# A change to a kernel

A Trainium2 kernel in raw Bass. Each change is traced through the code before it is run; then its result is given, and at the end why.

## The inputs

From the reference program:

~~~python
kernel_name = 'mk_seq_postln_d2_jaxref_r4_42e2cf'
~~~

The reference program's inputs, by name, type and shape:

~~~text
L0_attn_x: float32 [2, 1024, 512]
L0_attn_wq: float32 [512, 512]
L0_attn_wk: float32 [512, 128]
L0_attn_wv: float32 [512, 128]
L0_attn_wo: float32 [512, 512]
L0_ffn_w_fc: float32 [2048, 512]
L0_ffn_w_proj: float32 [512, 2048]
L1_attn_Wqk: float32 [512, 512]
L1_attn_bqk: float32 [512]
L1_attn_Wv: float32 [512, 512]
L1_attn_bv: float32 [512]
L1_attn_Wu: float32 [512, 512]
L1_attn_bu: float32 [512]
L1_attn_Wo: float32 [512, 512]
L1_attn_bo: float32 [512]
L1_attn_ln_g: float32 [512]
L1_attn_ln_b: float32 [512]
L1_ffn_gate_w: float32 [16, 512]
L1_ffn_w_gate_up: float32 [16, 512, 704]
L1_ffn_w_down: float32 [16, 352, 512]
L1_ffn_shared_gate_up: float32 [512, 1408]
L1_ffn_shared_down: float32 [704, 512]
~~~

## The kernel

This version passes the check below. Parts that the changes do not touch are left out, as marked.

~~~python
from contextlib import ExitStack
import numpy as np
import concourse.bass as bass
from concourse import mybir
P = 128
D = 512
KC = D // P
B, N = 2, 1024
NT = B * N // P
TB = N // P
HQ, HKV, HD = 32, 8, 16
GQ = HQ // HKV
KV = HKV * HD
FF = 4 * D
HL = 16
DL = D // HL
NE, TOPK, FE = 16, 2, 352
# ... lines 18 to 21 left out
STEPS = -(-(B * N * TOPK // GS + NE - 1) // LANES)
NG = LANES * STEPS
# ... lines 24 to 28 left out
F32, F16, BF16 = mybir.dt.float32, mybir.dt.float16, mybir.dt.bfloat16
# ... lines 30 to 36 left out
        for l, fn in stages:
# ... lines 38 to 53 left out
def unrolled(n, stages):
    for s in range(n + max(lag for lag, _ in stages)):
        for lag, fn in stages:
            if 0 <= s - lag < n:
                fn(s - lag)
def after(eng, sem, count):
    if not isinstance(count, int) or count > 0:
        eng.wait_ge(sem, count)
class Phase:
    def __init__(self, nc, name):
        self.nc, self.name = nc, name
        self.ctx, self.sem_ctx, self.held = ExitStack(), ExitStack(), []
# ... lines 66 to 81 left out
    def sb(self, name, shape, dt):
        return self.ctx.enter_context(self.nc.sbuf_tensor(f"{self.name}_{name}", shape, dt))
    def ps(self, name, shape, dt):
        return self.ctx.enter_context(self.nc.psum_tensor(f"{self.name}_{name}", shape, dt))
    def sem(self, name):
        self.held.append(self.sem_ctx.enter_context(self.nc.semaphore(f"{self.name}_{name}")))
        return self.held[-1]
    def sems(self, names):
        return [self.sem(n) for n in names.split()]
# ... lines 91 to 93 left out
    last = None
# ... lines 95 to 98 left out
def transpose_parts(pe, out, parts, m):
    for part in range(2):
# ... lines 101 to 106 stand in the diff
        w_o = f.sb("w_o", [P, KC, D], F32)
        consts_in, wa_in, wo_in, first_in = f.sems("consts_in wa_in wo_in first_in")
        ident_done, hi_done, lo_done = f.sems("ident_done hi_done lo_done")
        rows = d["L0_attn_x"].rearrange("b (t p) n -> p (b t) n", p=P)
        with f.block() as block:
# ... lines 112 to 137 left out
            def _(dve):
# ... lines 139 to 142 left out
                dve.scalar_tensor_tensor(m.wo_l[:, :, :], w_o[:, :, :], WS, m.wo_h[:, :, :],
                                         ALU.mult, ALU.subtract).then_inc(lo_done, 1)
CHUNK = 2 * D
CHUNKS = D * FF // (P * CHUNK)
FIRST_UNIT = 3
def ternary_rows(d, w, c):
    if w == 0:
        return d["L0_ffn_w_fc"].rearrange("(c n p) k -> c p n k", n=2, p=P)[c]
# ... lines 151 to 158 stand in the diff
    with Phase(nc, f"qkv{b}") as f:
        x2 = [f.sb(f"x2{u}", [P, 2, D], F16) for u in range(2)]
        xT = [f.sb(f"xT{u}", [P, 2, KC, P], F16) for u in range(2)]
# ... lines 162 to 171 left out
        xh_done, xl_done, xt_done, xt_evac, proj_done, v_done = f.sems(
# ... lines 173 to 176 left out
        part = f.sb("part", [P, CHUNKS], F32)
        total = f.sb("total", [P, 1], F32)
        raw = m.wprojT[:, :, :].rearrange("p k n -> p (k n)").bitcast(F32).rearrange("p (u k) -> p u k", k=CHUNK)
        raw_in = [f.sem(f"raw_in{u}") for u in range(4)]
        abs_done, sum_done, tot_done = f.sems("abs_done sum_done tot_done")
        with f.block() as block:
# ... lines 183 to 192 left out
                def xt(t, u):
                    pe.wait_ge(xl_done, t + 1)
                    after(pe, xt_evac, t - 1)
                    transpose_parts(pe, ps_xt[u], x2[u], m).then_inc(xt_done, 1)
                def proj(t, u):
                    pe.wait_ge(xt_evac, t + 1)
                    after(pe, rope_done, t)
                    after(pe, v_done, t)
                    for at, size, out in ((0, D, ps_qkv[:, 0:D]), (D, KV, ps_qkv[:, D:D + KV]), (D + KV, KV, ps_v[:, 0:KV])):
                        last = products(pe, out, lambda k: xT[u][:, 0, k, :],
                                        lambda k: xT[u][:, 1, k, :], lambda k: m.wqkv_h[:, k, at:at + size],
                                        lambda k: m.wqkv_l[:, k, at:at + size], KC)
                    last.then_inc(proj_done, 1)
# ... lines 206 to 245 left out
            def _(dve):
# ... lines 247 to 272 left out
                def qlo(t, u):
# ... lines 274 to 276 left out
                def evac(t, u):
                    dve.wait_ge(tr_done, t + 1)
                    dve.tensor_copy(KT[:, :, bass.ds(t * P, P)], ps_k[:, :, :]).then_inc(kevac, 1)
                def threshold(t, u):
                    if t == TB - 1:
                        dve.wait_ge(sum_done, 1)
                        dve.tensor_reduce(total[:, :], ps_v[:, 0:CHUNKS], AX.X, ALU.add).then_inc(tot_done, 1)
                        dve.wait_ge(tot_done, 1)
                        dve.tensor_scalar(m.gamma[:, b:b + 1], total[:, :], 1.0 / (D * FF), None, ALU.mult)
                        dve.tensor_scalar(m.thr[:, 0, b:b + 1], total[:, :], 0.5 / (D * FF), 0.5e-6, ALU.mult, ALU.add)
                        dve.tensor_scalar(m.thr[:, 1, b:b + 1], total[:, :], -0.5 / (D * FF), -0.5e-6, ALU.mult, ALU.add)
                def size(t, u):
# ... lines 289 to 295 stand in the diff
                def xlo(t, u):
                    pool.wait_ge(xh_done, t + 1)
                    after(pool, xt_done, t - 1)
                    pool.tensor_tensor(x2[u][:, 1, :], m.X[:, t + b * TB, :], x2[u][:, 0, :],
                                       ALU.subtract).then_inc(xl_done, 1)
# ... lines 301 to 326 left out
        self.s_stats, self.s_mv, self.s_var, self.s_rstd, self.s_used = f.sems(
            f"{name}_stats {name}_mv {name}_var {name}_rstd {name}_used")
# ... lines 329 to 345 left out
def score_pairs(qt, jg):
    chunks = []
# ... lines 348 to 353 left out
UNITS = [(qt, jg) for qt in range(TB) for jg in range(2)]
QUADS = [(x, kt) for x, (qt, _) in enumerate(UNITS) for kt in range(qt + 1)]
TWO_CHUNKS = [sum(1 for qt, _ in UNITS[:x + 1] if qt >= 4) for x in range(len(UNITS))]
# ... lines 357 to 363 stand in the diff
    mode = None
# ... lines 365 to 382 stand in the diff
            ready.append((max(slot[ring % 2], o_end[nc_]), 1, "c"))
        if ns < len(scores):
            ready.append((slot[ring % 2], 2, "s"))
# ... lines 386 to 389 left out
        if nv < 2 * len(QUADS) and 2 * (nv // 2) + 1 < nt:
            x, kt = QUADS[nv // 2]
            when = exp_end[4 * (nv // 2) + 2 + nv % 2]
            if kt == 0 and nv % 2 == 0 and x:
# ... lines 394 to 408 stand in the diff
                out.append(("n", nn))
                dve = max(dve, residual_end[nn] + ROOT) + NORM
                nn += 1
            residual_end[nw] = dve = max(dve, pe + FILL) + RESIDUAL
            out.append(("w", nw))
            nw, mode = nw + 1, "full"
        if kind == "s":
# ... lines 416 to 420 left out
            out.append(("s", ring, x, qt, c, at, per, n))
            ring, ns, mode = ring + 1, ns + 1, "row"
            if ns == len(scores) or scores[ns][0] != x:
# ... lines 424 to 429 stand in the diff
            slot[ring % 2] = sums_end[nc_] = dve
            out.append(("c", ring, nc_))
            ring, nc_, mode = ring + 1, nc_ + 1, "full"
        if kind == "t":
# ... lines 434 to 441 left out
            nt, mode = nt + 1, "row"
        if kind == "v":
# ... lines 444 to 450 left out
            nv, mode = nv + 1, "column"
    out.append(("n", TB - 1))
    return out
# ... lines 454 to 459 stand in the diff
    with Phase(nc, f"attn{b}") as f:
        prob = [f.sb(f"prob{u}", [P, 2, 2, 256], F32) for u in range(4)]
        oT = [f.sb(f"oT{u}", [P, GQ, P], F32) for u in range(2)]
        mx = [f.sb(f"mx{u}", [P, 2, 2, 8], F32) for u in range(2)]
        top = [f.sb(f"top{u}", [P, 32], F16) for u in range(2)]
# ... lines 465 to 488 stand in the diff
                for kind, *a in ORDER:
                    if kind == "s":
# ... lines 491 to 538 left out
                    if kind == "c":
                        r, x = a
                        after(pe, ring_free, r - 1)
                        pe.wait_ge(o_evac, x + 1)
# ... lines 543 to 555 stand in the diff
                        after(pe, r_done, t)
                        products(pe, ps_y, lambda k: wT[t % 2][:, 0, k, :], lambda k: wT[t % 2][:, 1, k, :],
                                 lambda k: m.wo_h[:, k, :], lambda k: m.wo_l[:, k, :], KC).then_inc(y_done, 1)
            @block.scalar
            def _(act):
                for kind, *a in ORDER:
# ... lines 562 to 568 left out
                    if kind == "v":
                        x, kt = QUADS[a[0] // 2]
                        if kt < UNITS[x][0] or a[0] % 2 == 0:
                            continue
# ... lines 573 to 583 stand in the diff
                    dve.memset(top[u][:, :], 0.0).then_inc(clear_done, 1)
                dve.wait_ge(clear_done, 2)
                for kind, *a in ORDER:
                    if kind == "s":
                        r, x, qt, c, at, per, n = a
                        dve.wait_ge(ring_done, r + 1)
# ... lines 590 to 593 left out
                    if kind == "m":
                        x, = a
                        dve.wait_ge(ring_free, drained)
                        rows = top[x % 2][:, 0:16].rearrange("p (e a) -> p e a", e=2)
# ... lines 598 to 604 left out
                    if kind == "c":
# ... lines 606 to 616 left out
                                                     over[:, par, :, :, None].to_broadcast([P, 2, 4, HD]), ALU.mult)
# ... lines 618 to 626 stand in the diff
                        dve.scalar_tensor_tensor(r_[t % 2][:, :], ps_y, 1.0 / WS, m.X[:, t + b * TB, :],
                                                 ALU.mult, ALU.add).then_inc(r_done, 1)
                        dve.wait_ge(r_done, t + 1)
                        ln.statistics(dve, r_[t % 2][:, None, :], t, t % 2)
                    if kind == "n":
                        t, = a
                        ln.normalize(dve, m.X[:, t + b * TB, :], r_[t % 2][:, :], t, t % 2)
            @block.gpsimd
# ... lines 635 to 679 stand in the diff
        self.g = [f.sb(f"{name}_g{u}", [P, 1], F32) for u in range(2)]
        self.limit = [f.sb(f"{name}_limit{u}", [P, 2], F32) for u in range(2)]
        self.s_max, self.s_limit, self.s_clipped = f.sems(f"{name}_max {name}_limit {name}_clipped")
    def apply(self, dve, x, t, u):
# ... lines 684 to 689 left out
        dve.tensor_scalar(x, x, self.limit[u][:, 0:1], self.limit[u][:, 1:2], ALU.min,
                          ALU.max).then_inc(self.s_clipped, 1)
def ternary_ffn(nc, m, d):
    NB = FF // D
# ... lines 694 to 710 stand in the diff
        ln_x = LayerNorm(f, m, "lnx", 1e-6)
        sums = [f.sb(f"sums{u}", [P, NB], F32) for u in range(2)]
        whole = [f.sb(f"whole{u}", [P, 1], F32) for u in range(2)]
        spread = [f.sb(f"spread{u}", [P, 1], F32) for u in range(2)]
        var = [f.sb(f"var{u}", [P, 1], F32) for u in range(2)]
# ... lines 716 to 755 stand in the diff
                            for part in range(2):
# ... lines 757 to 772 stand in the diff
                    def fn(t):
                        for n in banks:
                            act.wait_ge(fc_done, t * NB + n + 1)
                            act.activation(h[t % 2][:, n, :], ps_fc[n][:, :], ACT.Gelu, scale=m.gamma[:, 0:1],
                                           accum_out=sums[t % 2][:, n:n + 1]).then_inc(gelu_done, 1)
                    return fn
# ... lines 779 to 797 stand in the diff
                    act.activation(hn[u][:, :], h[u][:, :, :].rearrange("p n k -> p (n k)"), ACT.Identity,
                                   scale=rstd[u][:, :], bias=shift[u][:, :]).then_inc(hn_done, 1)
                def next_high(t):
# ... lines 801 to 822 stand in the diff
                    after(dve, shift_done, t - 1)
                    dve.tensor_reduce(whole[u][:, :], sums[u][:, :], AX.X, ALU.add).then_inc(whole_done, 1)
                    dve.wait_ge(whole_done, t + 1)
                    dve.tensor_scalar(back[u][:, :], whole[u][:, :], -1.0 / FF, None, ALU.mult).then_inc(back_done, 1)
                def h_var(t):
                    u = t % 2
                    dve.wait_ge(square_done, t + 1)
                    dve.tensor_scalar(var[u][:, :], spread[u][:, :], 1.0 / FF, 1e-6, ALU.mult, ALU.add).then_inc(var_done, 1)
# ... lines 831 to 844 stand in the diff
                    ln_r.statistics(dve, r[u][:, None, :], t, u)
                def norm(t):
                    ln_r.normalize(dve, m.X[:, t, :], r[t % 2][:, :], t, t % 2)
                def next_low(t):
                    i, k = divmod(t, KC)
# ... lines 850 to 856 stand in the diff
                    u = t % 2
                    after(pool, hn_done, t - 1)
                    pool.wait_ge(var_done, t + 1)
                    pool.tensor_tensor(rstd[u][:, :], var[u][:, :], m.minus_half[:, :], ALU.pow).then_inc(rstd_done, 1)
                    pool.wait_ge(back_done, t + 1)
                    pool.wait_ge(rstd_done, t + 1)
                    pool.tensor_tensor(shift[u][:, :], back[u][:, :], rstd[u][:, :], ALU.mult).then_inc(shift_done, 1)
# ... lines 864 to 870 left out
        self.m, self.d, self.ring, self.first = m, d, ring, first * PIECES
        self.kept, self.count = count * PIECES, (count + shared) * PIECES
        self.raw = [f.sb(f"sp_raw{u}", [P, 2 * FE], F32) for u in range(ring)]
        self.parts = [f.sb(f"sp_parts{u}", [P, 2 * 2 * FE], F16) for u in range(ring)]
        self.raw_in = [f.sem(f"sp_raw_in{u}") for u in range(ring)]
# ... lines 876 to 883 left out
        _, k, kd, rows, width = self.piece(i)
# ... lines 885 to 889 left out
    def load(self, sp, i):
        e, k, kd, rows, width = self.piece(i)
        after(sp, self.lo_done, i - self.ring + 1)
        raw = self.raw[i % self.ring][0:rows, 0:width]
        sem = self.raw_in[i % self.ring]
        if kd is None and i < self.kept:
            sp.dma_start(raw, self.d["L1_ffn_w_gate_up"][e, k * P:(k + 1) * P, :]).then_inc(sem, 16)
        elif kd is None:
            both = self.d["L1_ffn_shared_gate_up"].rearrange("d (n x) -> d n x", n=2)
            sp.dma_start(raw.rearrange("p (n f) -> p n f", n=2), both[k * P:(k + 1) * P, :, 0:FE]).then_inc(sem, 16)
        elif i < self.kept:
            sp.dma_start(raw, self.d["L1_ffn_w_down"][e, kd * P:kd * P + rows, :]).then_inc(sem, 16)
        else:
            sp.dma_start(raw, self.d["L1_ffn_shared_down"][kd * P:kd * P + rows, :]).then_inc(sem, 16)
# ... lines 904 to 922 left out
        u, turn = i % self.ring, i // self.ring
        _, _, _, rows, width = self.piece(i)
# ... lines 925 to 929 left out
        _, _, _, rows, width = self.piece(i)
# ... lines 931 to 947 left out
        x2 = [f.sb(f"x2{u}", [P, 2, D], F16) for u in range(2)]
        xT = [f.sb(f"xT{u}", [P, 2, KC, P], F16) for u in range(2)]
# ... lines 950 to 959 left out
        xh_done, xl_done, xt_done, xt_evac, z_done, e_done, tanh_done, relu_done, k1_done = f.sems(
            "xh_done xl_done xt_done xt_evac z_done e_done tanh_done relu_done k1_done")
# ... lines 962 to 977 left out
                def xt(t):
                    u = t % 2
                    pe.wait_ge(xl_done, t + 1)
                    after(pe, xt_evac, t - 1)
                    transpose_parts(pe, ps_x[u], x2[u], m).then_inc(xt_done, 1)
# ... lines 983 to 1107 left out
        wT = [f.sb(f"wT{u}", [P, 2, KC, P], F16) for u in range(2)]
        r = [f.sb(f"r{u}", [P, D], F32) for u in range(2)]
        x2 = [f.sb(f"x2{u}", [P, 2, D], F16) for u in range(2)]
# ... lines 1111 to 1114 left out
        ps_y = [f.ps(f"ps_y{u}", [P, D], F32) for u in range(2)]
# ... lines 1116 to 1118 left out
        ln_r = LayerNorm(f, m, "lnr", 1e-5)
        q_done, n1_done, n2_done, w_done, wh_done, wl_done, wt_done, wt_evac, y_done, r_done = f.sems(
            "q_done n1_done n2_done w_done wh_done wl_done wt_done wt_evac y_done r_done")
        gate_in, g_done, gh_done, gl_done, xh_done, xl_done, xt_done, xt_evac, l_done, l_evac = f.sems(
            "gate_in g_done gh_done gl_done xh_done xl_done xt_done xt_evac l_done l_evac")
# ... lines 1124 to 1167 left out
                def xt(t):
                    pe.wait_ge(xl_done, t + 1)
                    after(pe, xt_evac, t)
                    transpose_parts(pe, ps_x, x2[t % 2], m).then_inc(xt_done, 1)
# ... lines 1172 to 1266 left out
        self.h2 = [f.sb(f"h2{u}", [P, 2, FE], F16) for u in range(2)]
        self.hT = [f.sb(f"hT{u}", [P, 2, 3, P], F16) for u in range(2)]
        self.ps_g = [[f.ps(f"ps_g{u}{n}", [P, FE], F32) for n in range(2)] for u in range(2)]
        self.ps_h = f.ps("ps_h", [P, 2, 3, P], F16)
        self.ps_y = [f.ps(f"ps_y{u}", [P, D], F32) for u in range(banks)]
        self.g_done, self.th_done, self.a_done, self.h_done, self.hh_done, self.hl_done = f.sems(
            "g_done th_done a_done h_done hh_done hl_done")
        self.ht_done, self.ht_evac, self.y_done, self.acc_done = f.sems("ht_done ht_evac y_done acc_done")
# ... lines 1275 to 1281 left out
    def turn(self, pe, t):
        pe.wait_ge(self.hl_done, t + 1)
        after(pe, self.ht_evac, t)
        for part in range(2):
            for k, (at, size) in enumerate(FCH):
                last = pe.transpose(self.ps_h[0:size, part, k, :], self.h2[t % 2][:, part, at:at + size], self.m.ident16[:, :])
        last.then_inc(self.ht_done, 1)
# ... lines 1289 to 1292 left out
        for k, (_, size) in enumerate(FCH):
# ... lines 1294 to 1400 left out
    NB = 2 * NT
# ... lines 1402 to 1418 left out
        rows = f.sb("rows", [STEPS, P], F32)
# ... lines 1420 to 1431 left out
        before = ps_pre[:, :].rearrange("p (b e) -> p b e", e=NE)
# ... lines 1433 to 1583 left out
        xT = [f.sb(f"xT{u}", [P, 2, KC, P], F16) for u in range(2)]
        th = [f.sb(f"th{u}", [P, FE], F32) for u in range(2)]
        hid = [f.sb(f"hid{u}", [P, FE], F32) for u in range(2)]
        h2 = [f.sb(f"h2{u}", [P, 2, FE], F16) for u in range(2)]
        hT = [f.sb(f"hT{u}", [P, 2, 3, P], F16) for u in range(2)]
# ... lines 1589 to 1591 left out
        ps_y = [f.ps(f"ps_y{u}", [P, D], F32) for u in range(2)]
# ... lines 1593 to 1595 left out
        hh_done, hl_done, ht_done, ht_evac, y_done, y_evac = f.sems("hh_done hl_done ht_done ht_evac y_done y_evac")
# ... lines 1597 to 1635 left out
                def xt(t):
                    u = t % 2
                    pe.wait_ge(x_in[u], 16 * (t // 2 + 1))
                    after(pe, xt_evac, t)
                    for part in range(2):
                        for k in range(KC):
                            last = pe.transpose(ps_x[:, part, k, :], xg[u][:, part * D + k * P:part * D + (k + 1) * P],
                                                m.ident16[:, :])
                    last.then_inc(xt_done, 1)
# ... lines 1645 to 1690 left out
                def hhi(t):
                    u = t % 2
                    act.wait_ge(h_done, t + 1)
                    after(act, ht_done, t - 1)
                    act.activation(h2[u][:, 0, :], hid[u][:, :], ACT.Copy).then_inc(hh_done, 1)
# ... lines 1696 to 1726 left out
                def hlo(t):
                    u = t % 2
                    dve.wait_ge(hh_done, t + 1)
                    after(dve, ht_done, t - 1)
                    dve.tensor_tensor(h2[u][:, 1, :], hid[u][:, :], h2[u][:, 0, :], ALU.subtract).then_inc(hl_done, 1)
# ... lines 1732 to 1748 left out
        def sb(name, shape, dt):
            return ctx.enter_context(nc.sbuf_tensor(name, shape, dt))
# ... lines 1751 to 1761 left out
        def sb(name, shape, dt):
            return ctx.enter_context(nc.sbuf_tensor(name, shape, dt))
# ... lines 1764 to 1777 left out
        m.slot = sb("slot", [P, 2 * NT], U32)
# ... lines 1779 to 1800 left out
def build(nc, d, out):
    m = Memory()
    with ExitStack() as ctx:
        def sb(name, shape, dt):
            return ctx.enter_context(nc.sbuf_tensor(name, shape, dt))
        m.X = sb("X", [P, NT, D], F32)
        m.consts = sb("consts", [P, TABLES + 32], F32)
        m.ident = m.consts[:, 0:P]
        m.masks = m.consts[:, P:4 * P].rearrange("p (a k) -> p a k", a=3)
        m.rope = m.consts[:, 4 * P:4 * P + 2 * TB * HD].rearrange("p (a t d) -> p a t d", a=2, d=HD)
        m.select = m.consts[:, TABLES:TABLES + 32]
        m.ones = sb("ones", [P, P], F32)
        m.ident16 = sb("ident16", [P, P], F16)
        m.identb = sb("identb", [P, P], BF16)
        m.masks16 = sb("masks16", [P, 3, P], BF16)
        m.minus_half = sb("minus_half", [P, 1], F32)
# ... lines 1817 to 1822 stand in the diff
        m.ws_g = m.arena[:, 0:size_g].rearrange("p (c k n f) -> p c k n f", c=2, k=KC, n=2)
        m.ws_d = m.arena[:, size_g:size_g + size_d].rearrange("p (c k n) -> p c k n", c=2, k=3)
        with ExitStack() as layer0:
            def l0(name, shape, dt):
                return layer0.enter_context(nc.sbuf_tensor(name, shape, dt))
            m.wfcT = l0("wfcT", [P, KC, FF], F16)
            m.wprojT = l0("wprojT", [P, FF // P, D], F16)
            with ExitStack() as attn:
                def la(name, shape, dt):
                    return attn.enter_context(nc.sbuf_tensor(name, shape, dt))
# ... lines 1833 to 1837 left out
                with nc.sbuf_tensor("O", [P, TB, D], F32) as m.O:
                    QT = m.arena[:, :].rearrange("p (h n) -> p h n", n=N)
                    with nc.sbuf_tensor("KT", [P, HKV, N], F16) as KT, \
                            nc.sbuf_tensor("V", [P, TB, HKV, 32], F32) as V:
# ... lines 1842 to 1858 left out
    rows, cols = np.arange(P)[:, None], np.arange(P)[None, :]
# ... lines 1860 to 1874 left out
    for (at, size), values in zip(_small_tables(), small):
# ... lines 1876 to 1895 left out
~~~

## The check

Each version is built for the chip and then run in the instruction-level simulator with its race detector on. The run must end, and the outputs must be finite and agree with the reference within bounds. A version can fail by a data race, a semaphore race, a deadlock, NaN or inf, wrong values, a read of memory that it has not written, or a refusal by the build. The simulator fills memory that was never written with NaN and refuses most reads of bytes that still belong to an earlier tile. The race detector takes semaphore waits and drains, with what follows from them, as order. Queue order serves between TensorE's matmuls and transposes, except in the row-tile case below; on another engine it does not order a compute instruction's write after an earlier compute instruction's read, whatever the distance. It also counts as data races, when nothing orders them, two engines on one PSUM bank and 32-partition quadrant, reads included; two matmuls from different row tiles of one tiling mode into one bank and quadrant; and two Pool instructions in which different Q7 cores both read or both write the same 16 partitions, the cores being counted from each operand's start partition. A wait on an engine's compute instruction covers its earlier compute instructions. Most reads of SBUF or PSUM bytes last written under another tensor's name are refused, padding included.

## Change 1, to the kernel above

~~~diff
--- before.py
+++ after.py
@@ -101,6 +101,10 @@
         for k in range(out.shape[2]):
             last = pe.transpose(out[:, part, k, :], parts[:, part, k * P:(k + 1) * P], m.ident16[:, :])
     return last
+def turn_rows(pe, out, rows, m):
+    for k in range(out.shape[1]):
+        last = pe.transpose(out[:, k, :], rows[:, k * P:(k + 1) * P], m.ident)
+    return last
 def load_and_prepare(nc, m, d):
     with Phase(nc, "prep") as f:
         w_qkv = f.sb("w_qkv", [P, KC, D + 2 * KV], F32)
@@ -151,8 +155,8 @@
     return d["L0_ffn_w_proj"].rearrange("(n p) (h k) -> n p h k", p=P, h=2)[c // 2, :, c % 2:c % 2 + 1, :]
 def ternary_columns(m, w, c):
     if w == 0:
-        return [m.wfcT[:, :, (2 * c + n) * P:(2 * c + n + 1) * P] for n in range(2)]
-    return [m.wprojT[:, 8 * (c % 2):8 * (c % 2) + 8, (c // 2) * P:(c // 2 + 1) * P]]
+        return m.wfcT[:, :, 2 * c * P:2 * (c + 1) * P].rearrange("p k (n r) -> p n k r", n=2)
+    return m.wprojT[:, 8 * (c % 2):8 * (c % 2) + 8, (c // 2) * P:(c // 2 + 1) * P].rearrange("p (n k) r -> p n k r", n=2)
 def project_qkv(nc, m, d, b, QT, KT, V):
     HB = HQ + 2 * HKV
     of = lambda fn: (lambda t: fn(t, t % 2))
@@ -289,7 +293,7 @@
                     dve.wait_ge(raw_in[t % 4], 16 * (t // 4 + 1))
                     dve.tensor_reduce(part[:, t:t + 1], raw[:, t % 4, :], AX.X, ALU.add,
                                       apply_absolute_value=True).then_inc(abs_done, 1)
-                unrolled(TB, [(1, of(xevac)), (2, of(rope)), (2, of(qlo)), (3, of(evac)), (1, of(size)), (3, of(threshold))])
+                unrolled(TB, [(1, of(xevac)), (2, of(rope)), (1, of(size)), (2, of(qlo)), (3, of(evac)), (3, of(threshold))])
             @block.gpsimd
             def _(pool):
                 pool.wait_ge(init_done, 3)
@@ -357,7 +361,7 @@
 def attention_order():
     PAIR, MASK, KEYS, VALUES, TURN, SWITCH, FILL = 0.22, 0.053, 0.24, 0.5, 0.45, 0.1, 0.17
     EXP, SUMS, ROWS, LANDING = 0.62, 0.9, 0.5, 2.4
-    CAST, LOW, TURNS, COPY, PRODUCT, RESIDUAL, ROOT, NORM = 0.63, 1.2, 0.45, 0.7, 2.6, 1.8, 0.7, 0.6
+    CAST, TURNS, COPY, PRODUCT, RESIDUAL, ROOT, NORM = 0.63, 0.45, 0.7, 2.6, 1.8, 0.7, 0.6
     scores = [(x, pair) for x, u in enumerate(UNITS) for pair in score_pairs(*u)]
     out = []
     pe = dve = act = 0.0
@@ -365,18 +369,21 @@
     slot = [0.0, 0.0]
     bank = [0.0, 0.0, 0.0]
     rows_in, exp_end, v_end, o_end, sums_end = {}, {}, {}, {}, {}
-    low_end, copy_end, residual_end = {}, {}, {}
-    ns = nt = nv = nc_ = ring = nh = nx = nw = nn = 0
+    copy_end, residual_end, piece_end = {}, {}, {}
+    COMPARE, PIECE_IN = 7.9, 3.0
+    pool, met, turned = 0.0, {}, {}
+    ns = nt = nv = nc_ = ring = nx = nw = nn = ny = 0
     last = [max(q for q, (y, _) in enumerate(QUADS) if y == x) for x in range(len(UNITS))]
-    while ns < len(scores) or nt < 2 * len(QUADS) or nv < 2 * len(QUADS) or nc_ < len(UNITS) or nw < TB:
+    while ns < len(scores) or nt < 2 * len(QUADS) or nv < 2 * len(QUADS) or nc_ < len(UNITS) or nw < TB or ny < CHUNKS:
+        done = len(piece_end)
+        if done < CHUNKS and min(done + 1, CHUNKS - 1) + FIRST_UNIT in met and (done < 2 or done - 2 in turned):
+            piece_end[done] = pool = max(pool, met[min(done + 1, CHUNKS - 1) + FIRST_UNIT],
+                                       met[done + FIRST_UNIT] + PIECE_IN, turned.get(done - 2, 0.0)) + COMPARE
         ready = []
-        if ns == len(scores) and nh < TB and nh < nx + 2 and sums_end.get(2 * nh + 1, 1e9) <= max(pe, act):
-            act = max(act, sums_end[2 * nh + 1]) + CAST
-            low_end[nh] = act + LOW
-            out.append(("h", nh))
-            nh += 1
-        if nx < nh and nx < nw + 2:
-            ready.append((max(low_end[nx], copy_end.get(nx - 1, 0.0)), 1.5, "x"))
+        if ny in piece_end:
+            ready.append((max(slot[ring % 2], piece_end[ny]), 1.4, "y"))
+        if ns == len(scores) and nx < TB and nx < nw + 2 and 2 * nx + 1 in sums_end:
+            ready.append((max(sums_end[2 * nx + 1], copy_end.get(nx - 1, 0.0)), 1.5, "x"))
         if nw < nx:
             ready.append((max(copy_end[nw], residual_end.get(nw - 1, 0.0)), 1.2, "w"))
         if nc_ in o_end:
@@ -394,15 +401,18 @@
                 when = max(when, o_end.get(x - 1, 1e9))
             if nv % 2 == 0 or nv // 2 < last[x] or x < 2 or x - 2 in sums_end:
                 ready.append((when, 3, "v"))
-        if not ready:
-            pe = max(pe, sums_end[2 * nh + 1])
-            continue
         when, _, kind = min((max(w, pe), p, k) for w, p, k in ready)
         if kind == "x":
             pe = when + TURNS + SWITCH * (mode != "full")
-            copy_end[nx] = dve = max(dve, pe + FILL) + COPY
+            act = max(act, pe + FILL) + CAST
+            copy_end[nx] = dve = max(dve, act) + COPY
             out.append(("x", nx))
             nx, mode = nx + 1, "full"
+        if kind == "y":
+            pe = when + TURNS + SWITCH * (mode != "full")
+            slot[ring % 2] = turned[ny] = dve = max(dve, pe + FILL) + COPY
+            out.append(("y", ring, ny))
+            ring, ny, mode = ring + 1, ny + 1, "full"
         if kind == "w":
             pe = when + PRODUCT + SWITCH * (mode != "full")
             if nn < nw:
@@ -424,6 +434,7 @@
                 out.append(("m", x))
                 dve += ROWS
                 rows_in[x] = dve + LANDING
+                met[x] = dve
         if kind == "c":
             pe = when + TURN + SWITCH
             dve = max(dve, pe + FILL) + SUMS
@@ -454,6 +465,7 @@
 def attend(nc, m, d, b, QT, KT, V):
     ORDER = attention_order()
     summed = {e[2]: e[1] + 1 for e in ORDER if e[0] == "c"}
+    pieced = {e[2]: e[1] + 1 for e in ORDER if e[0] == "y"}
     scored = max(e[1] + 1 for e in ORDER if e[0] == "s")
     mask_q = m.masks16[:, 0, :][:, None, :]
     mask_k = m.masks16[:, 1, :][:, None, :]
@@ -465,24 +477,20 @@
         mT = [f.sb(f"mT{u}", [P, 32], F16) for u in range(2)]
         rec = [f.sb(f"rec{u}", [P, 16], F32) for u in range(2)]
         ps_s = f.ps("ps_s", [P, 4, 512], F32)
-        ps_ot = ps_s[:, 1, :].bitcast(F16).rearrange("p (a k c) -> p a k c", a=2, k=KC)
+        ps_ot = ps_s[:, 1, :].rearrange("p (k c) -> p k c", k=KC)
         ps_t = f.ps("ps_t", [P, 3, 2, 256], F32)
         ps_o = f.ps("ps_o", [P, 512], F32)
         ring_done, ring_free, clear_done, top_done, mt_done = f.sems("ring_done ring_free clear_done top_done mt_done")
         mt_in = [f.sem(f"mt_in{u}") for u in range(2)]
         t_done, exp_done, v_done, o_evac, rec_done = f.sems("t_done exp_done v_done o_evac rec_done")
-        o2 = [f.sb(f"o2{u}", [P, 2, D], F16) for u in range(2)]
         wT = [f.sb(f"wT{u}", [P, 2, KC, P], F16) for u in range(2)]
         r_ = [f.sb(f"r{u}", [P, D], F32) for u in range(2)]
         ps_y = ps_s[:, 3, :]
-        oh_done, ol_done, ot_done, ot_evac, y_done, r_done = f.sems("oh_done ol_done ot_done ot_evac y_done r_done")
+        oh_done, ot_done, ot_evac, y_done, r_done = f.sems("oh_done ot_done ot_evac y_done r_done")
         ln = LayerNorm(f, m, "ln", 1e-5)
         raw = [f.sb(f"raw{u}", [P, CHUNK], F32) for u in range(2)]
         tern = [f.sb(f"tern{u}", [P, CHUNK], F16) for u in range(2)]
-        raw_in = [f.sem(f"raw_in{u}") for u in range(2)]
-        turned = [f.sem(f"turned{u}") for u in range(2)]
         neg_done, tern_done = f.sems("neg_done tern_done")
-        turns = len(ternary_columns(m, b, 0))
         with f.block() as block:
             @block.tensor
             def _(pe):
@@ -543,13 +551,19 @@
                         for slot in range(GQ):
                             last = pe.transpose(ps_s[:, 2 * (r % 2), slot * P:(slot + 1) * P], oT[x % 2][:, slot, :], m.ident)
                         last.then_inc(ring_done, 1)
+                    if kind == "y":
+                        r, c = a
+                        after(pe, ring_free, r - 1)
+                        pe.wait_ge(tern_done, c + 1)
+                        for n in range(8):
+                            last = pe.transpose(ps_s[:, 2 * (r % 2), :].bitcast(F16)[:, n * P:(n + 1) * P],
+                                                tern[c % 2][:, n * P:(n + 1) * P], m.ident16[:, :])
+                        last.then_inc(ring_done, 1)
                     if kind == "x":
                         t, = a
-                        pe.wait_ge(ol_done, t + 1)
+                        pe.wait_ge(ring_free, max(scored, summed[2 * t + 1]))
                         after(pe, ot_evac, t)
-                        if t == 0:
-                            pe.wait_ge(ring_free, scored)
-                        transpose_parts(pe, ps_ot, o2[t % 2], m).then_inc(ot_done, 1)
+                        turn_rows(pe, ps_ot, m.O[:, t, :], m).then_inc(ot_done, 1)
                     if kind == "w":
                         t, = a
                         pe.wait_ge(ot_evac, t + 1)
@@ -573,11 +587,11 @@
                         act.wait_ge(v_done, a[0] + 1)
                         after(act, ring_done, summed.get(x - 2, 0))
                         act.activation(oT[x % 2][:, :, :].rearrange("p a q -> p (a q)"), ps_o[:, :], ACT.Copy).then_inc(o_evac, 1)
-                    if kind == "h":
+                    if kind == "x":
                         t, = a
-                        act.wait_ge(ring_free, summed[2 * t + 1])
-                        after(act, ot_done, t - 1)
-                        act.activation(o2[t % 2][:, 0, :], m.O[:, t, :], ACT.Copy).then_inc(oh_done, 1)
+                        act.wait_ge(ot_done, t + 1)
+                        after(act, y_done, t - 1)
+                        act.activation(wT[t % 2][:, 0, :, :], ps_ot, ACT.Copy).then_inc(oh_done, 1)
             @block.vector
             def _(dve):
                 for u in range(2):
@@ -618,9 +632,13 @@
                         last.then_inc(ring_free, 1)
                     if kind == "x":
                         t, = a
-                        dve.wait_ge(ot_done, t + 1)
-                        after(dve, y_done, t - 1)
-                        dve.tensor_copy(wT[t % 2][:, :, :, :], ps_ot).then_inc(ot_evac, 1)
+                        dve.wait_ge(oh_done, t + 1)
+                        dve.tensor_tensor(wT[t % 2][:, 1, :, :], ps_ot, wT[t % 2][:, 0, :, :], ALU.subtract).then_inc(ot_evac, 1)
+                    if kind == "y":
+                        r, c = a
+                        dve.wait_ge(ring_done, r + 1)
+                        dve.tensor_copy(ternary_columns(m, b, c), ps_s[:, 2 * (r % 2), :].bitcast(F16).rearrange(
+                            "p (n k r) -> p n k r", n=2, k=KC)).then_inc(ring_free, 1)
                     if kind == "w":
                         t, = a
                         dve.wait_ge(y_done, t + 1)
@@ -635,45 +653,31 @@
             def _(pool):
                 def chunk(c):
                     u = c % 2
-                    pool.wait_ge(raw_in[u], 16 * (c // 2 + 1))
-                    after(pool, turned[u], 16 * turns * (c // 2))
+                    pool.wait_ge(m.piece_in[u], 16 * (CHUNKS // 2 * b + c // 2 + 1))
+                    if c >= 2:
+                        pool.wait_ge(ring_free, pieced[c - 2])
                     pool.tensor_scalar(tern[u][:, :], raw[u][:, :], m.thr[:, 1, b:b + 1], None, ALU.is_lt).then_inc(neg_done, 1)
                     pool.tensor_scalar(raw[u][:, :], raw[u][:, :], m.thr[:, 0, b:b + 1], None, ALU.is_gt).then_inc(neg_done, 1)
                     pool.wait_ge(neg_done, 2 * c + 2)
                     pool.tensor_tensor(tern[u][:, :], raw[u][:, :], tern[u][:, :], ALU.subtract).then_inc(tern_done, 1)
-                for c in range(CHUNKS):
-                    chunk(c)
+                def load(c):
+                    u = c % 2
+                    pool.wait_ge(mt_done, c + FIRST_UNIT + 1)
+                    after(pool, tern_done, c - 1)
+                    rows = ternary_rows(d, b, c)
+                    pool.dma_start(raw[u][:, :].rearrange("p (n k) -> p n k", n=rows.shape[1]), rows).then_inc(m.piece_in[u], 16)
+                unrolled(CHUNKS, [(0, load), (1, chunk)])
                 for kind, *a in ORDER:
-                    if kind == "h":
-                        t, = a
-                        pool.wait_ge(oh_done, t + 1)
-                        after(pool, ot_done, t - 1)
-                        pool.tensor_tensor(o2[t % 2][:, 1, :], m.O[:, t, :], o2[t % 2][:, 0, :], ALU.subtract).then_inc(ol_done, 1)
                     if kind == "w":
                         ln.root(pool, a[0], a[0] % 2)
             @block.sync
             def _(sp):
-                def turn(sp, c):
-                    sp.wait_ge(tern_done, c + 1)
-                    columns = ternary_columns(m, b, c)
-                    for n, out in enumerate(columns):
-                        size = CHUNK // len(columns)
-                        sp.dma_start_transpose(out=out, in_=tern[c % 2][:, n * size:(n + 1) * size]).then_inc(turned[c % 2], 16)
                 for x, (qt, jg) in enumerate(UNITS):
                     sp.wait_ge(mt_done, x + 1)
                     for i in range(4):
                         at = qt * P + 32 * i
                         sp.dma_start(QT[3 * HD:P:64, 8 * jg:8 * jg + 8, at:at + 32],
                                      mT[x % 2][32 * i:32 * i + 16, :]).then_inc(mt_in[x % 2], 16)
-                    c = x - FIRST_UNIT
-                    if 0 <= c < CHUNKS:
-                        after(sp, tern_done, c - 1)
-                        rows = ternary_rows(d, b, c)
-                        sp.dma_start(raw[c % 2][:, :].rearrange("p (n k) -> p n k", n=rows.shape[1]), rows).then_inc(raw_in[c % 2], 16)
-                    if 0 < c <= CHUNKS:
-                        turn(sp, c - 1)
-                for u in range(2):
-                    sp.wait_ge(turned[u], 16 * turns * CHUNKS // 2)
 class AbsmaxQuantizer:
     LIMIT = (128.0 - 1e-6) / 128.0
     def __init__(self, f, name):
@@ -694,17 +698,16 @@
     NK = FF // P
     with Phase(nc, "ffn") as f:
         xn = [f.sb(f"xn{u}", [P, D], F32) for u in range(2)]
-        x2 = [f.sb(f"x2{u}", [P, 2, D], F16) for u in range(2)]
         xT = [f.sb(f"xT{u}", [P, 2, KC, P], F16) for u in range(2)]
         h = [f.sb(f"h{u}", [P, NB, D], F32) for u in range(2)]
         hn = [f.sb(f"hn{u}", [P, FF], F32) for u in range(2)]
-        h2 = [f.sb(f"h2{u}", [P, 2, FF], F16) for u in range(2)]
         hT = [f.sb(f"hT{u}", [P, 2, NK, P], F16) for u in range(2)]
         r = [f.sb(f"r{u}", [P, D], F32) for u in range(2)]
         back = [f.sb(f"back{u}", [P, 1], F32) for u in range(2)]
         shift = [f.sb(f"shift{u}", [P, 1], F32) for u in range(2)]
         ps_fc = [f.ps(f"ps_fc{n}", [P, D], F32) for n in range(NB)]
         ps_y = [f.ps(f"ps_y{u}", [P, D], F32) for u in range(2)]
+        ps_t = [f.ps(f"ps_t{u}", [P, KC, P], F32) for u in range(2)]
         raw = [f.sb(f"raw{u}", [P, D], F32) for u in range(4)]
         raw_in = [f.sem(f"raw_in{u}") for u in range(4)]
         w1h_done, w1l_done = f.sems("w1h_done w1l_done")
@@ -716,40 +719,35 @@
         rstd = [f.sb(f"rstd{u}", [P, 1], F32) for u in range(2)]
         ln_r = LayerNorm(f, m, "lnr", 1e-5)
         q_x, q_h = AbsmaxQuantizer(f, "qx"), AbsmaxQuantizer(f, "qh")
-        xh_done, xl_done, fc_done, gelu_done, back_done, shift_done, hn_done = f.sems(
-            "xh_done xl_done fc_done gelu_done back_done shift_done hn_done")
+        fc_done, gelu_done, back_done, shift_done, hn_done = f.sems(
+            "fc_done gelu_done back_done shift_done hn_done")
         whole_done, square_done, var_done, rstd_done = f.sems("whole_done square_done var_done rstd_done")
-        hh_done, hl_done, y_done, r_done = f.sems("hh_done hl_done y_done r_done")
-        xt_in = [f.sem(f"xt_in{u}") for u in range(2)]
-        ht_in = [[f.sem(f"ht_in{u}{part}") for part in range(2)] for u in range(2)]
+        y_done, r_done = f.sems("y_done r_done")
+        turn_done, high_done, low_done = f.sems("turn_done high_done low_done")
+        X_TURN, H_TURN = 3, 5
+        order = []
+        for s in range(NT + H_TURN):
+            if 0 <= s - H_TURN < NT:
+                order += [(s - H_TURN, 0), (s - H_TURN, 1)]
+            if 0 <= s - X_TURN < NT:
+                order += [(s - X_TURN, None)]
+            if 0 <= s - H_TURN < NT:
+                order += [(s - H_TURN, 2), (s - H_TURN, 3)]
+        turn = {e: n for n, e in enumerate(order)}
         with f.block() as block:
             @block.sync
             def _(sp):
-                def xt(t):
-                    u = t % 2
-                    sp.wait_ge(xh_done, t + 1)
-                    sp.wait_ge(xl_done, t + 1)
-                    after(sp, fc_done, (t - 1) * NB)
-                    sp.dma_start_transpose(out=xT[u][:, :, :, :].rearrange("p a k c -> p (a k) c"),
-                                           in_=x2[u][:, :, :].rearrange("p a n -> p (a n)")).then_inc(xt_in[u], 16)
-                def ht(part):
-                    def fn(t):
-                        u = t % 2
-                        sp.wait_ge(hl_done if part else hh_done, t + 1)
-                        after(sp, y_done, t - 1)
-                        sp.dma_start_transpose(out=hT[u][:, part, :, :], in_=h2[u][:, part, :]).then_inc(ht_in[u][part], 16)
-                    return fn
                 def next_layer(t):
                     i, k = divmod(t, KC)
                     after(sp, w1l_done, t - 3)
                     w = d["L1_attn_" + ("Wqk", "Wv", "Wu", "Wo")[i]]
                     sp.dma_start(raw[t % 4][:, :], w[k * P:(k + 1) * P, :]).then_inc(raw_in[t % 4], 16)
-                unrolled(NT, [(0, next_layer), (3, xt), (5, ht(0)), (5, ht(1))])
+                unrolled(NT, [(0, next_layer)])
             @block.tensor
             def _(pe):
                 def fc(t):
                     u = t % 2
-                    pe.wait_ge(xt_in[u], 16 * (t // 2 + 1))
+                    pe.wait_ge(low_done, turn[t, None] + 1)
                     for n in range(NB):
                         after(pe, gelu_done, t * NB - (NB - n - 1))
                         for k in range(KC):
@@ -757,16 +755,34 @@
                                 last = pe.matmul(ps_fc[n][:, :], xT[u][:, part, k, :], m.wfcT[:, k, n * D:(n + 1) * D],
                                                  start=(k == 0 and part == 0), stop=(k == KC - 1 and part == 1))
                         last.then_inc(fc_done, 1)
-                def proj(t):
-                    u = t % 2
-                    after(pe, r_done, t - 1)
-                    for part in range(2):
-                        pe.wait_ge(ht_in[u][part], 16 * (t // 2 + 1))
-                        for k in range(NK):
-                            last = pe.matmul(ps_y[u][:, :], hT[u][:, part, k, :], m.wprojT[:, k, :],
-                                             start=(k == 0 and part == 0), stop=(k == NK - 1 and part == 1))
-                    last.then_inc(y_done, 1)
-                unrolled(NT, [(4, fc), (6, proj)])
+                def xt(t):
+                    n = turn[t, None]
+                    pe.wait_ge(q_x.s_clipped, t + 1)
+                    after(pe, low_done, n - 1)
+                    turn_rows(pe, ps_t[n % 2], xn[t % 2], m).then_inc(turn_done, 1)
+                def ht(*chunks):
+                    def fn(t):
+                        pe.wait_ge(q_h.s_clipped, t + 1)
+                        for c in chunks:
+                            n = turn[t, c]
+                            after(pe, low_done, n - 1)
+                            turn_rows(pe, ps_t[n % 2], hn[t % 2][:, c * D:(c + 1) * D], m).then_inc(turn_done, 1)
+                    return fn
+                def proj(*chunks):
+                    def fn(t):
+                        u = t % 2
+                        if chunks[0] == 0:
+                            after(pe, r_done, t - 1)
+                        for c in chunks:
+                            pe.wait_ge(low_done, turn[t, c] + 1)
+                            for part in range(2):
+                                for k in range(KC * c, KC * c + KC):
+                                    last = pe.matmul(ps_y[u][:, :], hT[u][:, part, k, :], m.wprojT[:, k, :],
+                                                     start=(k == 0 and part == 0), stop=(k == NK - 1 and part == 1))
+                        if chunks[-1] == KC - 1:
+                            last.then_inc(y_done, 1)
+                    return fn
+                unrolled(NT, [(4, fc), (H_TURN, ht(0, 1)), (6, proj(0, 1)), (X_TURN, xt), (H_TURN, ht(2, 3)), (6, proj(2, 3))])
             @block.scalar
             def _(act):
                 def gelu(*banks):
@@ -779,19 +795,23 @@
                 def square(t):
                     u = t % 2
                     act.wait_ge(back_done, t + 1)
-                    after(act, hl_done, t - 1)
+                    if t >= 2:
+                        act.wait_ge(turn_done, turn[t - 2, 3] + 1)
                     act.activation(hn[u][:, :], h[u][:, :, :].rearrange("p n k -> p (n k)"), ACT.Square,
                                    bias=back[u][:, :], accum_out=spread[u][:, :]).then_inc(square_done, 1)
                 def xhi(t):
-                    u = t % 2
-                    act.wait_ge(q_x.s_clipped, t + 1)
-                    after(act, xt_in[u], 16 * (t // 2))
-                    act.activation(x2[u][:, 0, :], xn[u][:, :], ACT.Copy).then_inc(xh_done, 1)
-                def hhi(t):
-                    u = t % 2
-                    act.wait_ge(q_h.s_clipped, t + 1)
-                    after(act, ht_in[u][0], 16 * (t // 2))
-                    act.activation(h2[u][:, 0, :], hn[u][:, :], ACT.Copy).then_inc(hh_done, 1)
+                    n = turn[t, None]
+                    act.wait_ge(turn_done, n + 1)
+                    after(act, fc_done, (t - 1) * NB)
+                    act.activation(xT[t % 2][:, 0, :, :], ps_t[n % 2][:, :, :], ACT.Copy).then_inc(high_done, 1)
+                def hhi(*chunks):
+                    def fn(t):
+                        for c in chunks:
+                            n = turn[t, c]
+                            act.wait_ge(turn_done, n + 1)
+                            after(act, y_done, t - 1)
+                            act.activation(hT[t % 2][:, 0, KC * c:KC * c + KC, :], ps_t[n % 2][:, :, :], ACT.Copy).then_inc(high_done, 1)
+                    return fn
                 def h_norm(t):
                     u = t % 2
                     act.wait_ge(shift_done, t + 1)
@@ -801,22 +821,23 @@
                     i, k = divmod(t, KC)
                     act.wait_ge(raw_in[t % 4], 16 * (t // 4 + 1))
                     act.activation(m.w1[:, i, 0, k, :], raw[t % 4][:, :], ACT.Copy, scale=WS).then_inc(w1h_done, 1)
-                unrolled(NT, [(4, gelu(0, 1, 2, 3)), (5, hhi), (4, square), (2, xhi), (4, h_norm), (1, next_high)])
+                unrolled(NT, [(4, gelu(0, 1, 2, 3)), (H_TURN, hhi(0, 1)), (4, square), (X_TURN, xhi), (H_TURN, hhi(2, 3)), (4, h_norm), (1, next_high)])
             @block.vector
             def _(dve):
                 def x_stats(t):
                     ln_x.statistics(dve, m.X[:, t, :][:, None, :], t, t % 2)
                 def x_norm(t):
                     u = t % 2
-                    after(dve, xl_done, t - 1)
+                    if t >= 2:
+                        dve.wait_ge(turn_done, turn[t - 2, None] + 1)
                     ln_x.normalize(dve, xn[u][:, :], m.X[:, t, :], t, u)
                     dve.wait_ge(ln_x.s_used, t + 1)
                     q_x.apply(dve, xn[u][:, :], t, u)
                 def xlo(t):
-                    u = t % 2
-                    dve.wait_ge(xh_done, t + 1)
-                    after(dve, xt_in[u], 16 * (t // 2))
-                    dve.tensor_tensor(x2[u][:, 1, :], xn[u][:, :], x2[u][:, 0, :], ALU.subtract).then_inc(xl_done, 1)
+                    n = turn[t, None]
+                    dve.wait_ge(high_done, n + 1)
+                    dve.tensor_tensor(xT[t % 2][:, 1, :, :], ps_t[n % 2][:, :, :], xT[t % 2][:, 0, :, :],
+                                      ALU.subtract).then_inc(low_done, 1)
                 def h_mean(t):
                     u = t % 2
                     dve.wait_ge(gelu_done, t * NB + NB)
@@ -831,14 +852,19 @@
                 def h_clip(t):
                     dve.wait_ge(hn_done, t + 1)
                     q_h.apply(dve, hn[t % 2][:, :], t, t % 2)
-                def hlo(t):
-                    u = t % 2
-                    dve.wait_ge(hh_done, t + 1)
-                    after(dve, ht_in[u][1], 16 * (t // 2))
-                    dve.tensor_tensor(h2[u][:, 1, :], hn[u][:, :], h2[u][:, 0, :], ALU.subtract).then_inc(hl_done, 1)
+                def hlo(*chunks):
+                    def fn(t):
+                        for c in chunks:
+                            n = turn[t, c]
+                            dve.wait_ge(high_done, n + 1)
+                            s = slice(KC * c, KC * c + KC)
+                            dve.tensor_tensor(hT[t % 2][:, 1, s, :], ps_t[n % 2][:, :, :], hT[t % 2][:, 0, s, :],
+                                              ALU.subtract).then_inc(low_done, 1)
+                    return fn
                 def residual(t):
                     u = t % 2
                     dve.wait_ge(y_done, t + 1)
+                    after(dve, ln_r.s_used, t - 1)
                     dve.scalar_tensor_tensor(r[u][:, :], ps_y[u][:, :], m.gamma[:, 1:2], m.X[:, t, :],
                                              ALU.mult, ALU.add).then_inc(r_done, 1)
                     dve.wait_ge(r_done, t + 1)
@@ -850,7 +876,7 @@
                     dve.wait_ge(w1h_done, t + 1)
                     dve.scalar_tensor_tensor(m.w1[:, i, 1, k, :], raw[t % 4][:, :], WS, m.w1[:, i, 0, k, :],
                                              ALU.mult, ALU.subtract).then_inc(w1l_done, 1)
-                unrolled(NT, [(5, h_clip), (8, norm), (4, h_mean), (7, residual), (5, hlo), (4, h_var), (0, x_stats), (2, xlo), (1, x_norm), (1, next_low)])
+                unrolled(NT, [(4, h_mean), (H_TURN, hlo(0, 1)), (7, residual), (X_TURN, xlo), (4, h_var), (H_TURN, hlo(2, 3)), (8, norm), (0, x_stats), (4, h_clip), (1, x_norm), (1, next_low)])
             @block.gpsimd
             def _(pool):
                 def h_root(t):
@@ -1817,6 +1843,7 @@
         m.gamma = sb("gamma", [P, 2], F32)
         m.thr = sb("thr", [P, 2, 2], F32)
         m.later_in = ctx.enter_context(nc.semaphore("later_in"))
+        m.piece_in = [ctx.enter_context(nc.semaphore(f"piece_in{u}")) for u in range(2)]
         m.arena = sb("arena", [P, 2 * 4 * KC * D], F16)
         m.w1 = m.arena[:, :].rearrange("p (i a k n) -> p i a k n", i=4, a=2, k=KC)
         size_g, size_d = 2 * KC * 2 * FE, 2 * 3 * D
~~~

### Trace

**1. Inventory, in diff order.**
- `turn_rows`: fp32 PE transposes through `m.ident`. `ternary_columns` now returns one 4-D view.
- qkv DVE list: `size` moves ahead of `qlo`.
- `attention_order`: "h" goes, "y" comes, with `piece_end`, `met` and `turned`.
- `attend` buffers: `o2`, `ol_done`, `raw_in` and `turned` go. `ps_ot` becomes fp32, on bank 1 of `ps_s`.
- `attend` engines: PE "y" in ring banks 0/2, PE "x" from `m.O`, ACT/DVE split into `wT`, Pool DMA loads on `m.piece_in`. SP loses loads and DMA transposes.
- FFN: `x2`, `h2` and DMA transposes go. `ps_t` ×2, `turn_done`, `high_done`, `low_done` and the list `order` come. `proj` is split, DVE/ACT lists are reordered, and an `s_used` wait is added.
- `build`: two `piece_in` semaphores.

**2. Space and operands.** FFN PSUM: `ps_fc` 4 + `ps_y` 2 + `ps_t` 2 (4·128·4 = 2048 bytes each) = 8 banks, exactly full. Attention keeps 4 + 3 + 1 = 8. SBUF only shrinks. `turn_rows` takes fp32 data and identity into fp32 PSUM, as the existing "c" transposes do. "y" writes fp16 into an fp16 view: 8·128·2 = 2048 bytes, one bank. The Trainium skill's PSUM page says 2-byte transposes write word pairs; unit-step runs of 128 keep every pair aligned. The subtractions read one PSUM and one SBUF tensor and write SBUF.

**3. Does "y" put columns in the right place?** For w=0, `tern` column n·512+k·128+j, row r, is row (2c+n)·128+r of the weight. Transposed block n·4+k lands at `wfcT[j, k, (2c+n)*P+r]`, which is what "p k (n r) -> p n k r" names. For w=1, block 4n+k is hidden chunk 8(c%2)+4n+k, and "(n k)" gives the same index. Both shapes are [P,2,4,128]. CHUNKS = 8, so all columns are filled.

**4. Piece loads.** Pool runs load0; load1, chunk0; load2, chunk1; … load7, chunk6; chunk7. load2 has `after(pool, tern_done, 1)`, so chunk0 has finished with `raw[0]`; load7 needs 6. chunk0 waits `piece_in[0]` ≥ 16, with load2 not yet issued, so no other DMA can fill the count. chunk7 in b=0 waits 64. In b=1 the waits start at 16·(4+0+1) = 80, and four loads per slot reach 128. Every load is waited for. chunk2 rewrites `tern[0]` after `ring_free >= pieced[0]`; DVE's copy y0 follows PE's read through `ring_done`. The two comparisons inside a chunk are unchanged.

**5. Can Pool, DVE and PE block each other?** y(c) needs chunk c, which sits after load(c+1), which waits `mt_done` c+5, that is "m" of unit c+4. The list emits "y" only once `piece_end[c]` exists, which requires `met[min(c+1,7)+3]`: unit c+4, or 10 for c=7. chunk(c) needs y(c-2); the list requires `done - 2 in turned`. These agree.

Pool's roots follow all chunks. Suppose "n" 0 stood before y5 in DVE's order: chunk7 would wait y5, y5 would stand behind n0, and n0 would wait the root. "x" is offered only when `ns == len(scores)`, and n0 comes only with the second "w". Piece 7 needs unit 10 only, and compare costs total 8·7.9 = 63.2. The cost lines of the score loop are left out, so the exact moment cannot be computed. Five later, longest score units still separate unit 10 from the first "x", and "y" has priority 1.4 ahead of "s" at 2. This order looks safe but is not fully proved by the printed lines.

**6. Can `ready` be empty?** If only "y" remains, the loop top sets the next `piece_end` before testing. If x is blocked by `nx < nw + 2`, "w" is ready. If sums are missing, the t/v/c work remains. No empty `min` appears.

**7. Ring and x.** PE y waits `ring_free` r−1, so slot r−2 is drained; DVE increments once per y. `summed` and `pieced` hold ring positions, so interleaving leaves them right. x(t) waits `max(scored, summed[2*t+1])`: scores have left bank 1 and O's tile is written by DVE. ACT copies after `ot_done`, and `after(act, y_done, t - 1)` frees `wT[t%2]` from product t−2. DVE subtracts after `oh_done`; PE's next turn waits `ot_evac`. Bank 1 never has two engines. c and y use banks 0/2, products bank 3.

**8. FFN turn numbering.** At step s=5, PE does (0,0),(0,1),(2,None),(0,2),(0,3), the same as `order`; ACT and DVE use that order too. Turn n waits `low_done` n−1, so n−2 was read by DVE, after ACT through `high_done`. At s=20 only t=15's four chunks remain, and no x turn; the last `proj` runs at s=21.

**9. FFN reuse.** `xn[t%2]` waits turn (t−2,None); `hn` waits (t−2,3). `xT` part 0 waits (t−1)·4 `fc_done`, so fc(t−2) is done; part 1 follows through `high_done`. `hT` waits `y_done` t−1. What frees `h` for gelu(t)? fc(t) waits xlo(t) on DVE at step t+3, behind hlo(0,1) of t−2, which follows turn (t−2,0), its clip and `hn_done`. Thus h_norm(t−2) has finished, and DVE has read `sums` already. `spread` is covered by `back_done`.

**10. FFN deadlock.** In step s, h_clip(s−4) needs h_norm(s−4), behind hhi(2,3) of s−5. That needs PE turns, whose `low_done` comes from hlo and xlo, all earlier on DVE. square(s−4) needs turn (s−6,3), from step s−1. h_var precedes hlo(2,3), but square precedes xhi on ACT, so no circle forms. Pool's list is left out; all DVE work feeding its roots (x_stats, h_mean, h_var, residual) stands ahead of h_clip.

**11. Residual before norm.** statistics(t+1) now precedes normalize(t), on alternate slots. The new `after(dve, ln_r.s_used, t - 1)` covers norm(t−2), one step earlier, before `r[u]` is overwritten.

**12. Accumulation.** proj starts at c=0, part 0, k=0 and stops at c=3, part 1, k=15. The turns between halves write other banks, so the accumulation bits of `ps_y` stay, as the Trainium skill's PSUM page limits clearing to one bank. `r_done` t−1 frees the bank before the first half.

**13. qkv.** `size` waits only its own DMA; moving it earlier delays no printed producer that it needs.

**14. Weighing.** No fault was found. The riskiest new access is DVE's "y" copy through the shared ring, closed by `dve.wait_ge(ring_done, r + 1)` and PE's `after(pe, ring_free, r - 1)`. The remaining doubt is a Pool/DVE circle in the generated order, or a rule in the omitted lines. The forecast is a pass.

Verdict before the run: it passes the check (chance of passing: 77 in 100).

### Result

The version passed the check. It also gave the right result on a Trainium2 chip.

## Why change 1 passed

A near version failed with a data race:

~~~text
RaceCondition: Single-core race (core 0)
WRITE(ffn_r0) without proper synchronization with prior op READ(ffn_r0) which is DVE instruction #1165, but this WRITE is only synchronized with DVE instructions through #1161.
[cut]
~~~

From that version to this one:

~~~diff
--- before.py
+++ after.py
@@ -491,5 +491,4 @@
         raw = [f.sb(f"raw{u}", [P, CHUNK], F32) for u in range(2)]
         tern = [f.sb(f"tern{u}", [P, CHUNK], F16) for u in range(2)]
-        raw_in = [f.sem(f"raw_in{u}") for u in range(2)]
         neg_done, tern_done = f.sems("neg_done tern_done")
         with f.block() as block:
@@ -655,5 +654,5 @@
                 def chunk(c):
                     u = c % 2
-                    pool.wait_ge(raw_in[u], 16 * (c // 2 + 1))
+                    pool.wait_ge(m.piece_in[u], 16 * (CHUNKS // 2 * b + c // 2 + 1))
                     if c >= 2:
                         pool.wait_ge(ring_free, pieced[c - 2])
@@ -667,5 +666,5 @@
                     after(pool, tern_done, c - 1)
                     rows = ternary_rows(d, b, c)
-                    pool.dma_start(raw[u][:, :].rearrange("p (n k) -> p n k", n=rows.shape[1]), rows).then_inc(raw_in[u], 16)
+                    pool.dma_start(raw[u][:, :].rearrange("p (n k) -> p n k", n=rows.shape[1]), rows).then_inc(m.piece_in[u], 16)
                 unrolled(CHUNKS, [(0, load), (1, chunk)])
                 for kind, *a in ORDER:
@@ -866,4 +865,5 @@
                     u = t % 2
                     dve.wait_ge(y_done, t + 1)
+                    after(dve, ln_r.s_used, t - 1)
                     dve.scalar_tensor_tensor(r[u][:, :], ps_y[u][:, :], m.gamma[:, 1:2], m.X[:, t, :],
                                              ALU.mult, ALU.add).then_inc(r_done, 1)
@@ -1844,4 +1844,5 @@
         m.thr = sb("thr", [P, 2, 2], F32)
         m.later_in = ctx.enter_context(nc.semaphore("later_in"))
+        m.piece_in = [ctx.enter_context(nc.semaphore(f"piece_in{u}")) for u in range(2)]
         m.arena = sb("arena", [P, 2 * 4 * KC * D], F16)
         m.w1 = m.arena[:, :].rearrange("p (i a k n) -> p i a k n", i=4, a=2, k=KC)
~~~

The easiest place to break is the reuse of `r[u]`.

The old list ran `(8, norm)` before `(7, residual)`. `norm(t - 2)` was then followed by `residual(t - 1)`, whose own `dve.wait_ge(r_done, ...)` covered it before `residual(t)`. The new list puts `norm` after `residual`, so that cover is lost.

While other work remains, waits inside later DVE functions such as `h_mean` can still cover the read. At the tail they run out. `norm(12)` stands at step 20, where `x_stats`, `h_clip`, `x_norm` and `next_low` have no trip. `residual(14)` follows at step 21 with no `h_mean` or `hlo` trip before it. Its `y_done` wait reaches only `hlo(0, 1)` of tile 15, through the `low_done` waits of the turns that PE queues ahead of the end of product 14; that `hlo` is in step 20 but stands ahead of `norm(12)`.

Tile 14 uses `ffn_r0`, the buffer in the message; the pair is likely this one. `after(dve, ln_r.s_used, t - 1)` waits for 13 there, one increment for each of norms 0 to 12. That the read comes no later than the increment rests on the unprinted `normalize`.

The trace in hindsight. The forecast was right. Step 11 decided it: it found the reversed order of `norm` and `residual` and closed it with the `s_used` wait. Step 11 did not show why the line is needed, namely that for tiles 14 and 15 no other DVE wait before the overwrite covers `norm(t - 2)`. Step 14 ranked the ring copy as riskier, while the near version raced on `ffn_r0`. Step 5 rested partly on the unprinted score costs and step 10 on the unprinted Pool list; the pass settles both for the simulator's run, and the chip run gave the right result. The near version on a chip: not run.

To carry over. When a software-pipelined list on one non-TensorE engine is reordered, check each buffer's overwrite against its last read in the final trips too, where the other stages, whose waits ordered the two by chance, no longer run.
